# Reuse of the two-slot fp32 remainder buffer on GpSimd in the three-way bf16 split of the Q and K projections

A Trainium2 kernel in raw Bass, reviewed for correctness before it was run.

## The reference

~~~python
import numpy as np
import jax
import jax.numpy as jnp
def _softmax(x, axis=-1):
    return jax.nn.softmax(x, axis=axis)
def _gelu(x):
    return jax.nn.gelu(x, approximate=True)
def _silu(x):
    return jax.nn.silu(x)
def _sigmoid(x):
    return jax.nn.sigmoid(x)
def _layernorm(x, axis=-1, eps=1e-05):
    m = jnp.mean(x, axis=axis, keepdims=True)
    v = jnp.var(x, axis=axis, keepdims=True)
    return (x - m) / jnp.sqrt(v + eps)
def _scatter_add(tgt, idx, src, axis=0):
    return tgt.at[idx].add(src)
def _segment_sum(src, seg, n):
    return jax.ops.segment_sum(src, seg, n)
kernel_name = 'mk_sandwich_d1_jaxref_r4_25b3a3'
def setup_inputs(seed: int=0):
    np.random.seed(seed)
    _w = jnp.asarray
    def _L0_attn_setup():
        import jax, jax.numpy as jnp
        import numpy as np
        D_MODEL = 256
        N_HEADS = 16
        LOCAL_W = 128
        GLOBAL_W = 256
        LN_EPS = 1e-05
        def _mha(x, W_in, b_in, W_out, b_out, mask):
            B, T, D = x.shape
            hd = D // N_HEADS
            qkv = x @ W_in.T + b_in
            q, k, v = jnp.split(qkv, 3, axis=-1)
            def heads(t):
                return t.reshape(B, T, N_HEADS, hd).transpose(0, 2, 1, 3)
            q, k, v = (heads(q), heads(k), heads(v))
            scale = 1.0 / jnp.sqrt(jnp.asarray(hd, x.dtype))
            scores = jnp.einsum('bhqd,bhkd->bhqk', q, k) * scale + mask
            a = jax.nn.softmax(scores, axis=-1)
            o = jnp.einsum('bhqk,bhkd->bhqd', a, v).transpose(0, 2, 1, 3).reshape(B, T, D)
            return o @ W_out.T + b_out
        def _sliding_window_attn(q, W_in, b_in, W_out, b_out, window):
            B, S, D = q.shape
            nw = (S + window - 1) // window
            pad = nw * window - S
            if pad > 0:
                q = jnp.pad(q, ((0, 0), (0, pad), (0, 0)))
            qw = q.reshape(B * nw, window, D)
            mask = jnp.triu(jnp.ones((window, window), dtype=q.dtype), k=1)
            out = _mha(qw, W_in, b_in, W_out, b_out, mask)
            return out.reshape(B, nw * window, D)[:, :S, :]
        key = jax.random.key(seed)
        ks = jax.random.split(key, 12)
        D = D_MODEL
        s = 1.0 / np.sqrt(D)
        pl, _ = jnp.linalg.qr(jax.random.normal(ks[0], (D, D), jnp.float32))
        pg, _ = jnp.linalg.qr(jax.random.normal(ks[1], (D, D), jnp.float32))
        return {'x': jax.random.normal(ks[2], (2, 1024, D), jnp.float32), 'proj_local': pl, 'proj_global': pg, 'Wl_in': jax.random.uniform(ks[3], (3 * D, D), jnp.float32, -s, s), 'bl_in': jnp.zeros((3 * D,), jnp.float32), 'Wl_out': jax.random.uniform(ks[4], (D, D), jnp.float32, -s, s), 'bl_out': jnp.zeros((D,), jnp.float32), 'Wg_in': jax.random.uniform(ks[5], (3 * D, D), jnp.float32, -s, s), 'bg_in': jnp.zeros((3 * D,), jnp.float32), 'Wg_out': jax.random.uniform(ks[6], (D, D), jnp.float32, -s, s), 'bg_out': jnp.zeros((D,), jnp.float32), 'fusion_w': jnp.ones((2,), jnp.float32), 'ln_gamma': jnp.ones((D,), jnp.float32), 'ln_beta': jnp.zeros((D,), jnp.float32)}
    _L0_attn_in = _L0_attn_setup()
    def _L0_ffn_setup():
        import math
        import jax, jax.numpy as jnp
        import numpy as np
        CAPACITY_FACTOR = 1.25
        key = jax.random.key(seed)
        ks = jax.random.split(key, 5)
        B, S, H, F, E = (4, 1024, 256, 256, 32)
        scale_in = 1.0 / math.sqrt(H)
        scale_mid = 1.0 / math.sqrt(F)
        return {'x': jax.random.normal(ks[0], (B, S, H), dtype=jnp.float32), 'w_router': jax.random.normal(ks[1], (H, E), dtype=jnp.float32) * scale_in, 'w_gate': jax.random.normal(ks[2], (E, H, F), dtype=jnp.float32) * scale_in, 'w_up': jax.random.normal(ks[3], (E, H, F), dtype=jnp.float32) * scale_in, 'w_down': jax.random.normal(ks[4], (E, F, H), dtype=jnp.float32) * scale_mid}
    _L0_ffn_in = _L0_ffn_setup()
    _d = {'L0_attn_x': _L0_attn_in['x'], 'L0_attn_proj_local': _L0_attn_in['proj_local'], 'L0_attn_proj_global': _L0_attn_in['proj_global'], 'L0_attn_Wl_in': _L0_attn_in['Wl_in'], 'L0_attn_bl_in': _L0_attn_in['bl_in'], 'L0_attn_Wl_out': _L0_attn_in['Wl_out'], 'L0_attn_bl_out': _L0_attn_in['bl_out'], 'L0_attn_Wg_in': _L0_attn_in['Wg_in'], 'L0_attn_bg_in': _L0_attn_in['bg_in'], 'L0_attn_Wg_out': _L0_attn_in['Wg_out'], 'L0_attn_bg_out': _L0_attn_in['bg_out'], 'L0_attn_fusion_w': _L0_attn_in['fusion_w'], 'L0_attn_ln_gamma': _L0_attn_in['ln_gamma'], 'L0_attn_ln_beta': _L0_attn_in['ln_beta'], 'L0_ffn_w_router': _L0_ffn_in['w_router'], 'L0_ffn_w_gate': _L0_ffn_in['w_gate'], 'L0_ffn_w_up': _L0_ffn_in['w_up'], 'L0_ffn_w_down': _L0_ffn_in['w_down']}
    _x0 = _d['L0_attn_x']
    _d['L0_attn_x'] = jax.random.normal(jax.random.fold_in(jax.random.key(seed), 1), (16, 512, 256), dtype=_x0.dtype)
    del _x0
    return _d
def reference(L0_attn_x, L0_attn_proj_local, L0_attn_proj_global, L0_attn_Wl_in, L0_attn_bl_in, L0_attn_Wl_out, L0_attn_bl_out, L0_attn_Wg_in, L0_attn_bg_in, L0_attn_Wg_out, L0_attn_bg_out, L0_attn_fusion_w, L0_attn_ln_gamma, L0_attn_ln_beta, L0_ffn_w_router, L0_ffn_w_gate, L0_ffn_w_up, L0_ffn_w_down):
    def _L0_attn_ref(x, proj_local, proj_global, Wl_in, bl_in, Wl_out, bl_out, Wg_in, bg_in, Wg_out, bg_out, fusion_w, ln_gamma, ln_beta):
        import jax, jax.numpy as jnp
        import numpy as np
        D_MODEL = 256
        N_HEADS = 16
        LOCAL_W = 128
        GLOBAL_W = 256
        LN_EPS = 1e-05
        def _mha(x, W_in, b_in, W_out, b_out, mask):
            B, T, D = x.shape
            hd = D // N_HEADS
            qkv = x @ W_in.T + b_in
            q, k, v = jnp.split(qkv, 3, axis=-1)
            def heads(t):
                return t.reshape(B, T, N_HEADS, hd).transpose(0, 2, 1, 3)
            q, k, v = (heads(q), heads(k), heads(v))
            scale = 1.0 / jnp.sqrt(jnp.asarray(hd, x.dtype))
            scores = jnp.einsum('bhqd,bhkd->bhqk', q, k) * scale + mask
            a = jax.nn.softmax(scores, axis=-1)
            o = jnp.einsum('bhqk,bhkd->bhqd', a, v).transpose(0, 2, 1, 3).reshape(B, T, D)
            return o @ W_out.T + b_out
        def _sliding_window_attn(q, W_in, b_in, W_out, b_out, window):
            B, S, D = q.shape
            nw = (S + window - 1) // window
            pad = nw * window - S
            if pad > 0:
                q = jnp.pad(q, ((0, 0), (0, pad), (0, 0)))
            qw = q.reshape(B * nw, window, D)
            mask = jnp.triu(jnp.ones((window, window), dtype=q.dtype), k=1)
            out = _mha(qw, W_in, b_in, W_out, b_out, mask)
            return out.reshape(B, nw * window, D)[:, :S, :]
        lqs = x @ proj_local
        gqs = x @ proj_global
        local_out = _sliding_window_attn(lqs, Wl_in, bl_in, Wl_out, bl_out, LOCAL_W)
        global_out = _sliding_window_attn(gqs, Wg_in, bg_in, Wg_out, bg_out, GLOBAL_W)
        w = jax.nn.softmax(fusion_w, axis=0)
        fused = w[0] * local_out + w[1] * global_out
        mu = jnp.mean(fused, axis=-1, keepdims=True)
        var = jnp.mean(jnp.square(fused - mu), axis=-1, keepdims=True)
        return (fused - mu) * jax.lax.rsqrt(var + LN_EPS) * ln_gamma + ln_beta
    def _L0_ffn_ref(x, w_router, w_gate, w_up, w_down):
        import math
        import jax, jax.numpy as jnp
        import numpy as np
        CAPACITY_FACTOR = 1.25
        B, S, H = x.shape
        E = w_gate.shape[0]
        T = B * S
        C = int(math.ceil(CAPACITY_FACTOR * T / E))
        xt = x.reshape(T, H)
        logits = xt @ w_router
        probs = jax.nn.softmax(logits, axis=-1)
        top1 = jnp.argmax(probs, axis=-1)
        gate = jnp.take_along_axis(probs, top1[:, None], axis=1)[:, 0]
        onehot = jax.nn.one_hot(top1, E, dtype=jnp.int32)
        pos = jnp.cumsum(onehot, axis=0)[jnp.arange(T), top1] - 1
        accepted = pos < C
        slot = jnp.where(accepted, top1 * C + pos, E * C)
        buf = jnp.zeros((E * C + 1, H), dtype=x.dtype).at[slot].set(xt)
        buf = buf[:E * C].reshape(E, C, H)
        g = jnp.einsum('ech,ehf->ecf', buf, w_gate)
        u = jnp.einsum('ech,ehf->ecf', buf, w_up)
        y = jnp.einsum('ecf,efh->ech', jax.nn.silu(g) * u, w_down)
        out_tok = y.reshape(E * C, H)[jnp.clip(slot, 0, E * C - 1)]
        out_tok = jnp.where(accepted[:, None], out_tok * gate[:, None], 0.0)
        return (xt + out_tok).reshape(B, S, H)
    x = L0_attn_x
    x = x + _layernorm(_L0_attn_ref(_layernorm(x, axis=-1), L0_attn_proj_local, L0_attn_proj_global, L0_attn_Wl_in, L0_attn_bl_in, L0_attn_Wl_out, L0_attn_bl_out, L0_attn_Wg_in, L0_attn_bg_in, L0_attn_Wg_out, L0_attn_bg_out, L0_attn_fusion_w, L0_attn_ln_gamma, L0_attn_ln_beta), axis=-1)
    x = x + _layernorm(_L0_ffn_ref(_layernorm(x, axis=-1), L0_ffn_w_router, L0_ffn_w_gate, L0_ffn_w_up, L0_ffn_w_down), axis=-1)
    return x
_drawn_inputs = setup_inputs
def setup_inputs(seed=0):
    import zlib
    import numpy as np
    out = dict(_drawn_inputs(seed))
    spreads = {'L0_attn_bl_in': (0.0, 0.1),
     'L0_attn_bl_out': (0.0, 0.1),
     'L0_attn_bg_in': (0.0, 0.1),
     'L0_attn_bg_out': (0.0, 0.1),
     'L0_attn_fusion_w': (1.0, 0.6),
     'L0_attn_ln_gamma': (1.0, 0.2),
     'L0_attn_ln_beta': (0.0, 0.1)}
    factors = {}
    for name, (base, spread) in spreads.items():
        noise = np.random.default_rng([zlib.crc32(name.encode()), seed]).standard_normal(out[name].shape)
        drawn = base * np.exp(spread * noise) if base else spread * noise
        out[name] = jnp.asarray(drawn.astype(out[name].dtype))
    for name, factor in factors.items():
        out[name] = (out[name] * factor).astype(out[name].dtype)
    return out
~~~

## The kernel before

This version failed with a data race:

~~~text
RaceCondition: Single-core race (core 0)
WRITE(rest) without proper synchronization with prior op READ(rest) which is Pool instruction #31, but this WRITE is only synchronized with Pool instructions through #30.
Prior Instruction I-3363 :  PL TensorTensor wait:S[mid_ready]>=1 out=[dt.bfloat16@parts_set+1024:[[6144, 128], [1, 512]]] in=[dt.float32@rest_set:[[1024, 128], [1, 512]], dt.bfloat16@parts_set+512:[[6144, 128], [1, 512]]] op=AluOpType.subtract  update:S[lo_ready]++1
Current Instruction I-3368 :  PL TensorTensor wait:S[mid_ready]>=1 out=[dt.float32@rest_set:[[1024, 128], [1, 512]]] in=[dt.float32@x32_set:[[1024, 128], [1, 512]], dt.bfloat16@parts_set+3072:[[6144, 128], [1, 512]]] op=AluOpType.subtract  update:S[rest_ready]++1
~~~

Parts that the change does not touch are left out, as marked.

~~~python
import concourse.bass as bass
from concourse import mybir
from contextlib import ExitStack
E_PARTS_Q = (0, 0, 0, 1, 1, 2)
E_PARTS_K = (0, 1, 2, 0, 1, 0)
def attention_moe_program(nc, T, x, pT_l, pT_g, winT_l, winT_g, woT_l, woT_g, bqk_l, bqk_g, bv_l, bv_g,
                          bo_l, bo_g, fusion_w, gamma, beta, w_router, w_gate, w_up, w_down, out):
    f32, bf16, u32 = mybir.dt.float32, mybir.dt.bfloat16, mybir.dt.uint32
    ALU, ACT, AX = mybir.AluOpType, mybir.ActivationFunctionType, mybir.AxisListType
    P = 128
    D = 256
    NH, HD = 16, 16
    WIN = 256
    NW = T // WIN
    E = 32
    CAP = -(-5 * T // (4 * E))
    NSLOT = E * CAP
    EPS = 1e-5
    QSCALE = 0.25
    UNITS = 24
    LU = 8
    GROUPS = 8
    NPART = 6 * HD
    KROWS = NPART + 3
    BROW = KROWS + 1
    CHUNKS = [(r, min(P, CAP - r)) for r in range(0, CAP, P)]
    NCH = len(CHUNKS)
    ROW = D + 4
    MEAN, RSTD, GATE, TOKEN = D, D + 1, D + 2, D + 3
    PIECES = [p_ for p_ in ((0, CAP // P, P), (CAP // P, 1, CAP % P)) if p_[1] * p_[2]]
    ZDMAS = 5
    ZREP = -(-NSLOT // P // ZDMAS)
    RING = 6
# ... lines 34 to 49 left out
    slots_d = nc.dram_tensor("slots_scratch", [NSLOT, ROW], f32).ap()
    with ExitStack() as ctx:
        def sb(name, shape, dt=f32, on=ctx):
            return on.enter_context(nc.sbuf_tensor(name, shape, dt))
        def sem(name):
            return ctx.enter_context(nc.semaphore(name))
# ... lines 56 to 146 left out
        banks = [ctx.enter_context(nc.psum_tensor(f"bank{n}", [P, 512], f32)) for n in range(8)]
# ... lines 148 to 175 left out
        rest_ready = sem("rest_ready")
        mid_ready = sem("mid_ready")
        lo_ready = sem("lo_ready")
        spread = [sem("spread_ql"), sem("spread_kl")]
        spread_g = [[sem(f"spread_{x}g{t}") for t in range(2)] for x in "qk"]
# ... lines 181 to 229 left out
        TR_USES = [("mT_g", 2, mT_ready[1], 1, 0), ("op", 3, f_ready, 1, 0), ("mT_l", 1, mT_ready[0], 1, 0)]
        PJ_USES = [("x2T", 4, x2T_ready, 1, 0), ("xnT", 0, xnT_ready, 1, 0), ("lg", 4, lg_ready, 1, 0), ("p0", 0, x32_ready, 4, 0),
                   ("p1", 0, x32_ready, 4, 1), ("cs", 4, cs_read, 1, 0), ("p2", 0, x32_ready, 4, 2), ("p3", 0, x32_ready, 4, 3),
                   ("v0", 1, v_ready, 2, 0), ("v1", 1, v_ready, 2, 1)]
        AT = {"split_g": 0, "x2T": 0, "xnT": 0, "fold_g1": 2, "mT_g": 2, "lg": 2, "o_norm": 2, "p0": 3, "top": 4, "p1": 5, "op": 5,
# ... lines 235 to 237 left out
        GROUP_AT = {3: 0, 5: 1, 7: 2, 9: 3, 13: 4, 17: 5, 21: 6}
        LAST_GROUP_AT = 1
# ... lines 240 to 256 left out
            before = read_before(uses, name, s, banks_of)
            if before:
                eng.wait_ge(*before)
        def pj_bank(name):
            return PJ[[u[0] for u in PJ_USES].index(name) % 2]
        def steps(eng, one):
            for s in range(NW + 4):
                one((None, s), s % 2)
        def expert_turns(eng, one, tail=0):
            turns = (E - RING) // RING
            for e in range(RING):
                one((None, e))
            with eng.Fori(0, turns) as i:
                for n in range(RING):
                    one((i, RING + n))
            for e in range(RING * (turns + 1), E + tail):
                one((None, e))
        def eexists(e):
            return e[0] is not None or 0 <= e[1] < E
        def eth(e, per=1, k=0):
            i, n = e
            n = n * per + k + 1
            return n if i is None else i * (RING * per) + n
        def ering(e, size, per):
            i, n = e
            n = per * (n // size + 1)
            return n if i is None else i * (RING // size * per) + n
        def enum(e):
            return e[1] if e[0] is None else e[0] * RING + e[1]
        def alternate(w, per):
            i, n = w
            n = per * (n // 2 + 1)
            return n if i is None else i * per + n
        def stages(s):
            return [w if exists(w) else None for w in (s, back(s, 1), back(s, 2), back(s, 3), back(s, 4))]
        def q_stack(par, b, h, lo, n, rows=KROWS):
            return stack[0:rows, par, b, 0, h % 8, h // 8, lo:lo + n]
        def k_stack(par, b, h, lo, n, rows=KROWS):
            return stack[0:rows, par, b, 1, h % 8, h // 8, lo:lo + n]
        ACT_NORMS = (0, 1, 2, 3)
        block = ctx.enter_context(nc.Block())
        @block.sync
        def _(sp):
            for b, (p_, w_) in enumerate(((pT_l, winT_l), (pT_g, winT_g))):
                sp.dma_start(pT[:, b, :, :], p_.rearrange("(c p) n -> p c n", p=P)).then_inc(w_in[b], 16)
                sp.dma_start(winT[:, b, :, :], w_.rearrange("(c p) n -> p c n", p=P)).then_inc(w_in[b], 16)
            sp.dma_start(xw[:, 1, :, :], x_w[1]).then_inc(x_in[1], 16)
            sp.dma_start(gamma_row[:, :], gamma.partition_broadcast(P)).then_inc(wo_in, 16)
            sp.dma_start(beta_row[:, :], beta.partition_broadcast(P)).then_inc(wo_in, 16)
            sp.dma_start(wr[:, :, :], w_router.rearrange("(c p) n -> p c n", p=P)).then_inc(wo_in, 16)
            sp.wait_ge(w_fold, 8)
            sp.wait_ge(bias_ps, 1)
            sp.wait_ge(const_dve, 1)
            sp.wait_ge(const_pool, 1)
            for p_ in range(2):
                for kind, (b, qk, lo, hi) in enumerate(((0, 1, NPART, KROWS), (1, 1, NPART, BROW), (1, 0, KROWS, BROW))):
                    sp.dma_start(stack[lo:hi, p_, b, qk, :, :, :].rearrange("r h t n -> r (h t) n"),
                                 behind[lo - NPART:hi - NPART, kind, :, :].rearrange("r a n -> r (a n)").unsqueeze(1).to_broadcast([hi - lo, NH, WIN])
                                 ).then_inc(behind_in, 16)
            def zero_slots(n):
                dst = slots_d.rearrange("(p g) f -> p g f", p=P)[:, n * ZREP:min((n + 1) * ZREP, NSLOT // P), :]
                sp.dma_start(dst, zeros[:, :].unsqueeze(1).to_broadcast(list(dst.shape))).then_inc(zeroed, 16)
            def expert_weights(e):
                r, before = e[1] % 3, (e[0], e[1] - 3)
                if eexists(before):
                    wait_alone(sp, gu_full, eth(before, 2, 1))
                for n in range(3):
                    if n == 2 and eexists(before):
                        wait_alone(sp, ye_full, eth(before))
                    sp.dma_start(ew[:, r, n, :, :], w_e[n][bass.ds(enum(e), 1)].rearrange("e p c f -> (e p) c f")
                                 ).then_inc((gu_in, gu_in, down_in)[n][r], 16)
            w_e = [w.rearrange("e (c p) f -> e p c f", p=P) for w in (w_gate, w_up, w_down)]
            def spread_local(j, a, par):
                for part, ready in enumerate((x32_ready, mid_ready, lo_ready)):
                    wait_alone(sp, ready, nth(a, 4, j))
                    for g in range(6):
                        if (E_PARTS_Q, E_PARTS_K)[j][g] == part:
                            sp.dma_start(stack[HD * g:HD * g + HD, par, 0, j, :, :, :].rearrange("d h t n -> d h (t n)"),
                                         parts[:, j, part, :]).then_inc(spread[j], 16)
            def spread_global(j, t, w, par):
                for part, ready in enumerate((x32_ready, mid_ready, lo_ready)):
                    wait_alone(sp, ready, nth(w, 4, 2 + j))
                    for g in range(6):
                        if (E_PARTS_Q, E_PARTS_K)[j][g] == part:
                            sp.dma_start(stack[HD * g:HD * g + HD, par, 1, j, :, t, :],
                                         parts[:, 2 + j, part, t * WIN:(t + 1) * WIN]).then_inc(spread_g[j][t], 16)
            def maxima_in(b, w, par):
                wait_alone(sp, mT_ready[b], nth(w, 1))
                sp.dma_start(stack[NPART:KROWS, par, b, 0, :, :, :].rearrange("r h t n -> r (h t) n"), mT[:, b, :]
                             ).then_inc(m_in[b], 16)
            def step(s, par):
                a, b, c, d, f = stages(s)
                ahead = back(s, -2)
                if b:
                    if d:
                        wait_alone(sp, s2_full, nth(d, UNITS, UNITS - 1))
                    spread_global(0, 1, b, 1 - par)
                    spread_global(1, 1, b, 1 - par)
                if c:
                    maxima_in(1, c, par)
                if a and (ahead[0] is not None or ahead[1] < NW):
                    wait_alone(sp, xn_ready, nth(a, 1))
                    sp.dma_start(xw[:, par, :, :], x_w[bass.ds(num(ahead), 1)].rearrange("w p q f -> (w p) q f")
                                 ).then_inc(x_in[par], 16)
                if f:
                    wait_alone(sp, o_ready, nth(f, 1))
                    sp.dma_start(out_w[bass.ds(num(f), 1)].rearrange("w p q f -> (w p) q f"), obuf[:, :, :]).then_inc(o_out, 16)
                if a:
                    if c:
                        wait_alone(sp, s2_full, nth(c, UNITS, LU - 1))
                    spread_local(0, a, par)
                    spread_local(1, a, par)
                if d:
                    if exists(back(d, 2)):
                        wait_alone(sp, x1_ready, nth(back(d, 2), 1))
                    sp.dma_start(xr[:, 1 - par, :, :], x_w[bass.ds(num(d), 1)].rearrange("w p q f -> (w p) q f")
                                 ).then_inc(xr_in[1 - par], 16)
                if b:
                    maxima_in(0, b, 1 - par)
                if a:
                    if c:
                        wait_alone(sp, s2_full, nth(c, UNITS, UNITS - 9))
                    spread_global(0, 0, a, par)
                    spread_global(1, 0, a, par)
                if s[0] is None and s[1] < 3:
                    for n in range(s[1], ZDMAS, 3):
                        zero_slots(n)
                if s[0] is None and s[1] == NW:
                    for e in range(3):
                        expert_weights((None, e))
            steps(sp, step)
            sp.wait_ge(pv_full, GROUPS * NW)
            sp.wait_ge(scat, 32 * NW)
            rows_e = slots_d.rearrange("(e r) f -> e r f", e=E)
            def expert(e):
                r, before = e[1] % RING, (e[0], e[1] - RING)
                if eexists(before):
                    wait_alone(sp, oe_ready, eth(before))
                for n, (lo, m) in enumerate(CHUNKS):
                    sp.dma_start(erows[0:m, r, n, :], rows_e[bass.ds(enum(e), 1), lo:lo + m, :].rearrange("e r f -> (e r) f")
                                 ).then_inc(er_in[r], 16)
                if e[0] is not None or e[1] >= 3:
                    expert_weights(e)
            expert_turns(sp, expert)
            sp.wait_ge(o_out, 16 * NW)
            for r in range(RING):
                sp.wait_ge(oe_out[r], 16 * NCH * len(range(r, E, RING)))
        @block.gpsimd
        def _(pool):
            pool.memset(ident[:, :], 0.0)
            pool.memset(identb[:, :], 0.0)
            pool.memset(tri[:, :], 1.0)
            pool.memset(earlier[:, :], 1.0)
            pool.memset(onesb[:, :], 1.0)
            pool.memset(mhalf[:, :], -0.5)
            pool.memset(eps2[:, :], EPS)
            pool.memset(neps2[:, :], -EPS)
            pool.memset(one_eps2[:, :], 1.0 + EPS)
            pool.memset(minus1[:, :], -1.0)
            pool.iota(left[:, :], pattern=[[-P, 2]], base=T, channel_multiplier=-1, allow_small_or_imprecise_dtypes=True)
            pool.iota(iota_e[:, :], pattern=[[1, E]], base=0, channel_multiplier=0, allow_small_or_imprecise_dtypes=True)
            pool.drain()
            for m in (ident, identb):
                pool.affine_select(out=m[:, :], in_=m[:, :], compare_op=ALU.not_equal, fill=1.0,
                                   base=0, pattern=[[-1, P]], channel_multiplier=1)
            pool.affine_select(out=tri[:, :], in_=tri[:, :], compare_op=ALU.is_gt, fill=0.0,
                               base=0, pattern=[[-1, P]], channel_multiplier=1)
            pool.affine_select(out=earlier[:, :], in_=earlier[:, :], compare_op=ALU.is_gt, fill=0.0,
                               base=0, pattern=[[1, P]], channel_multiplier=-1)
            pool.memset(behind[:, :, :, :], 1.0)
            pool.drain()
            for kind, tile in ((1, 0), (2, 1)):
                pool.affine_select(out=behind[:, kind, tile, :], in_=behind[:, kind, tile, :], compare_op=ALU.not_equal, fill=0.0,
                                   base=-(BROW - 1 - NPART), pattern=[[0, P]], channel_multiplier=1)
            pool.drain().then_inc(const_pool, 1)
            def inv_std(n, w):
                wait(pool, ln_var[n], w)
                if n in ACT_NORMS:
                    pool.tensor_tensor(nm[:, n, :], mv[:, n, :, 0], minus1[:, :], ALU.mult)
                pool.tensor_tensor(ve[:, n, :], mv[:, n, :, 1], eps2[:, :], ALU.add).then_inc(ve_made[n], 1)
                wait(pool, ve_made[n], w)
                last = pool.tensor_tensor(rstd[:, n, :], ve[:, n, :], mhalf[:, 0:2], ALU.pow)
                if n in ACT_NORMS:
                    last.then_inc(rstd_made[n], 1)
                    wait(pool, rstd_made[n], w)
                    last = pool.tensor_tensor(mr[:, n, :], nm[:, n, :], rstd[:, n, :], ALU.mult)
                last.then_inc(ln_rstd[n], 1)
            def inv_std_again(w):
                wait(pool, rstd_made[3], w)
                pool.tensor_tensor(ve[:, 4, :], rstd[:, 3, :], rstd[:, 3, :], ALU.mult).then_inc(rstd_sq_made, 1)
                wait(pool, rstd_sq_made, w)
                pool.tensor_tensor(ve[:, 4, :], ve[:, 4, :], neps2[:, :], ALU.mult).then_inc(rstd_sq_scaled, 1)
                wait(pool, rstd_sq_scaled, w)
                pool.tensor_tensor(ve[:, 4, :], ve[:, 4, :], one_eps2[:, :], ALU.add).then_inc(ve_made[4], 1)
                wait(pool, ve_made[4], w)
                wait(pool, o_norm, back(w))
                pool.tensor_tensor(rstd[:, 4, :], ve[:, 4, :], mhalf[:, 0:2], ALU.pow).then_inc(ln_rstd[4], 1)
            def remainder(j, a):
                wait(pool, x32_ready, a, 4, j)
                if j < 2:
                    wait(pool, mid_ready, back(a), 4, j + 2)
                else:
                    wait(pool, mid_ready, a, 4, j - 2)
                pool.tensor_tensor(rest[:, j % 2, :], x32[:, j % 2, :], parts[:, j, 0, :], ALU.subtract
                                   ).then_inc(rest_ready, 1)
            def low_part(j, a):
                wait(pool, mid_ready, a, 4, j)
                pool.tensor_tensor(parts[:, j, 2, :], rest[:, j % 2, :], parts[:, j, 1, :], ALU.subtract
                                   ).then_inc(lo_ready, 1)
            def step(s, par):
                a, b, c, d, f = stages(s)
                nxt = back(s, -1)
                if f:
                    wait(pool, o_norm, f)
                    pool.tensor_tensor(obuf[:, :, :], obuf[:, :, :], x1[:, :, :], ALU.add).then_inc(o_ready, 1)
                if a:
                    remainder(0, a)
                    remainder(1, a)
                if d:
                    inv_std(1, d)
                if a:
                    low_part(0, a)
                    low_part(1, a)
                if d:
                    wait(pool, n1_ready, d)
                    pool.tensor_tensor(ybuf[:, :, :], fbuf[:, :, :], gamma_row[:, :].unsqueeze(1).to_broadcast([P, 2, D]), ALU.mult
                                       ).then_inc(y_scaled, 1)
                    wait(pool, y_scaled, d)
                    pool.tensor_tensor(ybuf[:, :, :], ybuf[:, :, :], beta_row[:, :].unsqueeze(1).to_broadcast([P, 2, D]), ALU.add
                                       ).then_inc(y_ready, 1)
                if f:
                    pool.wait_ge(zeroed, 16 * ZDMAS)
                    wait_alone(pool, slot_ready, nth(f, 1))
                    for q in range(2):
                        pool.indirect_dma_start(
                            out=slots_d, out_offset=bass.IndirectOffsetOnAxis(ap=slot_u[:, q:q + 1], axis=0),
                            in_=xrow[:, q, :], in_offset=None, bounds_check=NSLOT - 1, oob_is_err=False).then_inc(scat, 16)
                if a:
                    remainder(2, a)
                if d:
                    inv_std(2, d)
                if a:
                    remainder(3, a)
                if d:
                    wait(pool, z_ready, d)
                    if exists(back(d)):
                        pool.wait_ge(scat, nth(back(d), 32, 31))
                    wait(pool, xn2_ready, back(d))
                    pool.wait_ge(xr_in[1 - par], xr_count(d))
                    pool.tensor_tensor(x1[:, :, :], ybuf[:, :, :], xr[:, 1 - par, :, :], ALU.add).then_inc(x1_ready, 1)
                if a:
                    low_part(2, a)
                if a and (nxt[0] is not None or nxt[1] < NW):
                    inv_std(0, nxt)
                if a:
                    low_part(3, a)
                if d:
                    inv_std(3, d)
                    inv_std_again(d)
            def xr_count(d):
                i, n = d
                n = 16 * (n // 2 + 1)
                return n if i is None else i * 16 + n
            inv_std(0, (None, 0))
            steps(pool, step)
            pool.wait_ge(o_out, 16 * NW)
            def expert(e):
                last, old = back(e), back(e, 2)
                if eexists(old):
                    r = old[1] % RING
                    pool.wait_ge(ne_ready, eth(old))
                    for lo, n, m in PIECES:
                        done = pool.tensor_tensor(zb[0:m, r, lo:lo + n, :], zb[0:m, r, lo:lo + n, :],
                                                  erows[0:m, r, lo:lo + n, 0:D], ALU.add)
                    done.then_inc(oe_ready, 1)
                    wait_alone(pool, oe_ready, eth(old))
                    for n, (lo, m) in enumerate(CHUNKS):
                        pool.indirect_dma_start(
                            out=out_t, out_offset=bass.IndirectOffsetOnAxis(ap=idx_e[0:m, r, n:n + 1], axis=0),
                            in_=zb[0:m, r, n, :], in_offset=None, bounds_check=T - 1, oob_is_err=False).then_inc(oe_out[r], 16)
                if eexists(last):
                    pool.wait_ge(ve_ready, eth(last))
                    pool.tensor_tensor(rs_e[:, last[1] % 2, :], ve_e[:, last[1] % 2, :], mhalf[:, 0:NCH], ALU.pow
                                       ).then_inc(rs_ready, 1)
            expert_turns(pool, expert, tail=2)
        @block.scalar
        def _(act):
            act.dma_start(xw[:, 0, :, :], x_w[0]).then_inc(x_in[0], 16)
            act.dma_start(fus[:, :], fusion_w.partition_broadcast(P)).then_inc(wo_in, 16)
            for b, (o_, k_, v_, c_) in enumerate(((woT_l, bqk_l, bv_l, bo_l), (woT_g, bqk_g, bv_g, bo_g))):
                for h in range(4):
                    for half in range(2):
                        lo, at = 64 * half + HD * h, 32 * h + HD * half
                        act.dma_start(bv[at:at + HD, 2 * b:2 * b + 2], v_[lo:lo + HD, :]).then_inc(wo_in, 16)
                        act.dma_start(wo[at:at + HD, 2 * b:2 * b + 2, :], o_.rearrange("(c p) n -> p c n", p=P)[lo:lo + HD, :, :]
                                      ).then_inc(wo_in, 16)
                act.dma_start(bqk[:, b, :], k_).then_inc(wo_in, 16)
                act.dma_start(bo[:, b, :], c_.partition_broadcast(P)).then_inc(wo_in, 16)
            act.wait_ge(fus_sem, 1)
            act.activation(fus_e[:, :], fus[:, :], ACT.Exp, bias=fus_m[:, 0:1]).then_inc(fus_exp, 1)
            n = 0
            for b in range(2):
                for c in range(2):
                    act.wait_ge(w_fold, n + 1)
                    act.activation(weff[:, b, c, 0:512].rearrange("p (x d h) -> p x d h", d=HD, h=8),
                                   banks[n][:, :].rearrange("p (x h d) -> p x d h", d=HD, h=8), ACT.Copy)
                    act.wait_ge(w_fold, n + 2)
                    act.activation(weff[:, b, c, 512:768], banks[n + 1][:, 0:256], ACT.Copy).then_inc(w_fold_out, 1)
                    n += 2
            def exps(u, c):
                wait(act, s2_full, c, UNITS, u)
                if u < 8:
                    wait(act, pv_full, back(c), GROUPS, 6 + u // 4)
                elif u < 16:
                    wait(act, pv_full, c, GROUPS, (u - 8) // 2)
                else:
                    wait(act, pv_full, c, GROUPS, 4 + (u - 16) // 4)
                act.activation(pt[:, u % 8, :], S2[u % 2][:, :], ACT.Exp).then_inc(p_ready, 1)
            def projected(j, a, dst):
                b, qk = j // 2, j % 2
                bank = pj_bank(f"p{j}")
                for t in range(2):
                    last = act.activation(dst[:, t * WIN:(t + 1) * WIN], bank[:, t * WIN:(t + 1) * WIN], ACT.Identity,
                                          bias=bqk[:, b, 2 * qk + t:2 * qk + t + 1], scale=QSCALE if qk == 0 else 1.0)
                return last
            def projected_high(j, a):
                wait(act, pj_full, a, 4, j)
                if exists(back(a)):
                    for landed in ([spread[j]] if j < 2 else spread_g[j - 2]):
                        act.wait_ge(landed, nth(back(a), 96, 95))
                projected(j, a, parts[:, j, 0, :])
            def projected_full(j, a):
                wait(act, rest_ready, a if j >= 2 else back(a), 4, (j - 2) % 4)
                projected(j, a, x32[:, j % 2, :]).then_inc(x32_ready, 1)
            def mid_part(j, a):
                wait(act, rest_ready, a, 4, j)
                act.activation(parts[:, j, 1, :], rest[:, j % 2, :], ACT.Copy).then_inc(mid_ready, 1)
            def v_out(q, b, par):
                wait(act, v_full, b, 2, q)
                wait(act, pv_full, back(b, 2), GROUPS, GROUPS - 1)
                act.activation(v_pad[:, par, q, :, :, 0:HD],
                               pj_bank(f"v{q}")[:, :].rearrange("p (b h d) -> p b h d", b=2, d=HD), ACT.Copy
                               ).then_inc(v_ready, 1)
            def norm(n, dst, src, sem_, w):
                wait(act, ln_rstd[n], w)
                for q in range(2):
                    last = act.activation(dst[:, q, :], src[:, q, :], ACT.Identity, bias=mr[:, n, q:q + 1], scale=rstd[:, n, q:q + 1])
                last.then_inc(sem_, 1)
            def first_norm(w, par):
                wait(act, xnT_full, back(w))
                norm(0, xn, xw[:, par, :, :], xn_ready, w)
            def norm_again(w):
                wait(act, ln_rstd[4], w)
                for q in range(2):
                    last = act.activation(obuf[:, q, :], xn2[:, q, :], ACT.Copy, scale=rstd[:, 4, q:q + 1])
                last.then_inc(o_norm, 1)
            first_norm((None, 0), 0)
            def maxima_out(b, a):
                wait(act, mT_full[b], a)
                if exists(back(a)):
                    act.wait_ge(m_in[b], nth(back(a), 16, 15))
                act.activation(mT[:, b, :], TR[0:48, 0:WIN // 2].bitcast(bf16), ACT.Copy).then_inc(mT_ready[b], 1)
            def step(s, par):
                a, b, c, d, f = stages(s)
                for k in range(UNITS):
                    if c:
                        exps(k, c)
                    if f and k == AT["x2T"]:
                        wait(act, x2T_full, f)
                        act.activation(xn2T[:, :, :].rearrange("p c n -> p (c n)"), pj_bank("x2T")[:, :], ACT.Copy).then_inc(x2T_ready, 1)
                    if a and k == AT["xnT"]:
                        wait(act, xnT_full, a)
                        wait(act, v_full, back(a, 2), 2, 1)
                        act.activation(xnT[:, par, :, :].rearrange("p c n -> p (c n)"), pj_bank("xnT")[:, :], ACT.Copy
                                       ).then_inc(xnT_ready, 1)
                    if c and k == AT["mT_g"]:
                        maxima_out(1, c)
                    if f and k == AT["o_norm"]:
                        if exists(back(f)):
                            act.wait_ge(o_out, nth(back(f), 16, 15))
                        norm_again(f)
                    for j in range(4):
                        if a and k == AT[f"p{j}"]:
                            projected_high(j, a)
                        if a and k == AT[f"p{j}"] + 1:
                            projected_full(j, a)
                        if a and k == AT[f"mid{j}"]:
                            mid_part(j, a)
                    if f and k == AT["gate"]:
                        wait(act, lg_ready, f)
                        for q in range(2):
                            last = act.activation(egate[:, q, :], lg[:, q, :], ACT.Exp, bias=ntop[:, q:q + 1],
                                                  accum_out=gsum[:, q:q + 1])
                        last.then_inc(gsum_ready, 1)
                    if d and k == AT["f1"]:
                        norm(1, fbuf, fbuf, n1_ready, d)
                    if b and k == AT["mT_l"]:
                        maxima_out(0, b)
                    if d and k == AT["z"]:
                        norm(2, ybuf, ybuf, z_ready, d)
                    if a and exists(back(a, -1)) and k == AT["first_norm"]:
                        first_norm(back(a, -1), 1 - par)
                    if d and k == AT["xn2"]:
# ... lines 660 to 1113 left out
def kernel(**inputs):
# ... lines 1115 to 1121 left out
    for name, a in arrays.items():
        args[name] = nc.dram_tensor(name, a.shape, mybir.dt.from_np(a.dtype), kind="ExternalInput").ap()
    args["out"] = nc.dram_tensor("out", shape, mybir.dt.float32, kind="ExternalOutput").ap()
# ... lines 1125 to 1146 left out
~~~

## The change

Each of the four Q/K projections of a window is split into three bf16 parts. ScalarE writes the high part and the fp32 copy, GpSimd subtracts to get the remainder, ScalarE rounds it to the middle part, and GpSimd subtracts again to get the low part. The remainder lives in two slots shared by the four projections. The change makes the refill of a slot wait for the low part that last read it, counted by `lo_ready`, where before it waited for the middle part.

~~~diff
--- before.py
+++ after.py
@@ -453,11 +453,11 @@
                 pool.tensor_tensor(rstd[:, 4, :], ve[:, 4, :], mhalf[:, 0:2], ALU.pow).then_inc(ln_rstd[4], 1)
             def remainder(j, a):
                 wait(pool, x32_ready, a, 4, j)
                 if j < 2:
-                    wait(pool, mid_ready, back(a), 4, j + 2)
+                    wait(pool, lo_ready, back(a), 4, j + 2)
                 else:
-                    wait(pool, mid_ready, a, 4, j - 2)
+                    wait(pool, lo_ready, a, 4, j - 2)
                 pool.tensor_tensor(rest[:, j % 2, :], x32[:, j % 2, :], parts[:, j, 0, :], ALU.subtract
                                    ).then_inc(rest_ready, 1)
             def low_part(j, a):
                 wait(pool, mid_ready, a, 4, j)
~~~

## The check

The check is the build for the chip, then a run in the instruction-level simulator with its race detector on. The run must end, and the outputs must be finite and agree with the reference within bounds. The ways it can end:

A. it passes
B. a data race: two accesses to the same memory (SBUF, PSUM or DRAM) that nothing orders, a PSUM bank conflict among them
C. a semaphore race: a wait that different increments can meet, or an increment or clear that is not ordered with a wait and can change what the wait sees
D. deadlock or hang: instructions wait on each other for ever, whether the build finds the cycle, the simulator stops, or the run times out
E. NaN or inf turns up in an output or on the way
F. wrong values: finite, but they differ from the reference by more than the check allows
G. a read of memory that was never written or still holds another tile's data, or an access out of bounds
H. the build refuses the kernel: no space, an operand or instruction that the hardware rules do not allow, or a check of the builder such as low-precision accumulation
I. the chip stops the program with an error

## The review, before the run

**Remainder slots.** `rest[:, j % 2, :]` is written by `remainder(j)`. It is read by ScalarE in `mid_part(j)` and by GpSimd in `low_part(j)`.

The old wait on `mid_ready` covered only the ScalarE reader. The detector does not count program order on Pool as ordering, and the Trainium skill's GPSIMD page says the eight cores are not held together between consecutive instructions.

**New wait, step by step.** `lo_ready` is raised only by `low_part`, on one engine, in the order 0, 1, 2, 3 per window.
- `remainder(2, a)` waits for 4a+1, which is `low_part(0, a)`.
- `remainder(3, a)` waits for 4a+2, which is `low_part(1, a)`.
- `remainder(0, a)` waits for 4(a-1)+3 and `remainder(1, a)` for 4(a-1)+4. These are `low_part(2)` and `low_part(3)` of the previous window.
- Each is the last reader of the slot being filled. In window 0 the first two have no predecessor.

**The ScalarE reader is still covered.** `low_part(j)` opens with `wait(pool, mid_ready, a, 4, j)`. Pool has therefore passed `mid_part(j)` before `lo_ready` can rise, and dropping the direct `mid_ready` wait loses nothing.

**No new cycle.** Every awaited `low_part` stands earlier in Pool's own program, either earlier in the same step or in the previous one. Its own `mid_ready` wait was already ahead of `remainder` in that queue. No dependency on another engine is added.

**Read after write on `rest`.** `low_part(j)` waits for `mid_ready`, and `mid_part` waits for `rest_ready` of the same j. The remainder is complete by then.

**`x32` slots.** `projected_full(j)` waits for `rest_ready` of `(j - 2) % 4`, in the same window for j of 2 or 3 and in the previous window otherwise. That is the only reader of the slot, so this is safe.

**`parts`.** `projected_high` waits for 96 per window on `spread[j]`, or on both `spread_g` halves. Those six DMAs include part 2, issued after `lo_ready`, so landing implies that `remainder`, `mid_part` and `low_part` of the previous window are done. The writes to parts 1 and 2 inherit this through ScalarE order and `mid_ready`.

**Semaphore races.** SP and Pool both wait on `lo_ready` with a threshold, one engine raises it, and nothing visible clears it. The total is 128 over 32 windows. The next window's DMAs on `spread[j]` start only after `projected_high` saw the previous 96, so counts do not mix.

**Other Pool hazards in the early steps.** With no `d` or `f` stage, only the remainders, the low parts and `inv_std(0, nxt)` run.
- Inside `inv_std`, `ve_made` and `rstd_made` order the chain.
- Reuse of `rstd[:, 0, :]` against `first_norm` is covered because Pool has passed `mid_ready` of j = 2, which ScalarE raises after the earlier `first_norm`.
- From step 3 on, `x1`, `ybuf` and `obuf` are tied by `z_ready`, `n1_ready`, `o_norm`, `y_scaled`, `xn2_ready`, `scat` and the waits inside `inv_std`, among others.

**Shapes and numerics.** The strides fit: 6144 is 4·3·512 and 1024 is 2·512. The operands do not change. hi + mid + lo still rebuilds the fp32 projection closely. The closed form in `inv_std_again`, 1 + eps − eps·rstd², is right.

**Least trusted place.** The old run stopped in the first window, so this listing has no evidence for later steps. The interleaving of Pool's queue with ScalarE's `AT` schedule matters most there. `first_norm` must come after `mid2`, because Pool runs `low_part(2)` before `inv_std(0, nxt)`. Part of `AT` and the PE and DVE programs are not shown. A second race or a wait cycle there is the main remaining risk, but the change does not touch it.

Chances: A 76%, B 11%, C 2%, D 4%, E 1%, F 4%, G 1%, H 1%, I 0%.

Forecast: A

## The result

The version passed the check. It also gave the right result on a Trainium2 chip.

## Why

The earlier run names the pair that had no order. The READ is a subtraction whose output starts at `parts_set+1024`. The parts of one projection take 3·512 = 1536 elements, so this is part 2 of j = 0, which is `low_part(0, a)`. The WRITE takes `parts_set+3072` as input, which is part 0 of j = 2, so it is `remainder(2, a)` refilling `rest[:, 0, :]`.

Both waited on `mid_ready` at 1, which counts to the first window. `mid_ready` says that ScalarE has read the slot in `mid_part(0)`. It says nothing about the second reader, which sits on GpSimd itself. The message says the write was synchronized with Pool only through #30 while the read was #31, so standing earlier in the Pool program was not enough.

The new waits name that second reader. In the code shown, `lo_ready` is raised only by `low_part`, and a step issues those calls in the order 0, 1, 2, 3.
- `wait(pool, lo_ready, a, 4, j - 2)` asks for 4a+1 at j = 2 and 4a+2 at j = 3. These are `low_part(0, a)` and `low_part(1, a)`.
- `wait(pool, lo_ready, back(a), 4, j + 2)` asks for 4(a-1)+3 and 4(a-1)+4. These are `low_part(2)` and `low_part(3)` of the window before.

In all four cases this is the last reader of the slot being written.

The ScalarE reader is not lost. `low_part` starts with `wait(pool, mid_ready, a, 4, j)`, so an increment of `lo_ready` already implies that `mid_part(j)` has finished.

The wait closes no cycle. In Pool order `low_part(0)` and `low_part(1)` come before `remainder(2)` and `remainder(3)`. `low_part(2)` and `low_part(3)` stand late in the previous step, ahead of the next `remainder(0)`. Every awaited increment thus belongs to an instruction already issued on the same queue.

The neighbouring buffers hold by the same chain. An `x32` slot is refilled in `projected_full` only after `rest_ready` for the projection that last used it. A `parts` slot is refilled only after `act.wait_ge(landed, nth(back(a), 96, 95))`, which is six DMAs of 16. Both `E_PARTS_Q` and `E_PARTS_K` contain part 2, and its DMA waits for `lo_ready`. Landing therefore implies that both subtractions of the previous window are done.

Small slips would break this; none of them was run.
- Moving `remainder(2, a)` ahead of `low_part(0, a)` would leave Pool waiting on its own later instruction.
- Swapping `low_part(0)` and `low_part(1)` would let the count 4a+1 be met by the reader of the other slot.
- Using index j instead of j - 2 in the second wait would ask for an increment that only a later `low_part(j, a)` can give.

The arithmetic is unchanged: the same two subtractions per projection and the same copies feed the same stacks, and the outputs agreed with the reference.

The evidence does not settle which individual ordering in the MoE half or in the later steps is tight. On that point the passing run shows that it ended and that no race was reported there. Nor does it settle whether the old version would have given wrong numbers on the chip, for which no run is shown.

## On a chip

This version gave the right result on a Trainium2 chip, so no gap showed for it. The Trainium skill's GPSIMD Engine Reference reports that stale reads can occur, measured on trn2, when one Pool instruction reads partitions that a different core wrote in the one before. Whether the old version's missing wait would have shown on silicon rests on nothing shown.

## The review in hindsight

The forecast was right. The deciding step was the count of the new waits: "`remainder(2, a)` waits for 4a+1, which is `low_part(0, a)`", together with the check that "Each is the last reader of the slot being filled". The second necessary step was the one on ScalarE, that `lo_ready` cannot rise before `mid_part(j)` because `low_part` itself waits for `mid_ready`. The third was that every awaited `low_part` stands earlier in Pool's own program, which rules out a self-wait.

One supporting remark was looser than it read. The review backed the detector's finding with the skill's GPSIMD page on unsynchronised cores. That page's measured hazard is a read of partitions that a different core wrote. `remainder` and `low_part` both work on the same 128 partitions of `rest`, so each core meets only its own share there. The tool message alone establishes that Pool program order did not count. The conclusion does not change.

## What to carry to other kernels

When a buffer slot is refilled, list every reader of the old contents, those on the writing engine included, and check that the waits before the refill order it behind each of them. Program order on GpSimd did not satisfy the race detector in the run above. When replacing one wait by another, show that the new semaphore implies the dropped one and, where the waiting engine itself raises it, that the awaited increment belongs to an instruction earlier in that engine's queue.
